# Four-layer residual graph network with per-layer normalisation, batched over four lanes

A Trainium2 kernel in raw Bass, and a series of changes to it. Each change is traced through the code, then its result is given.

The kernel handles the batch in groups of four lanes, and each lane has its own SBUF buffers and two PSUM banks, `bank0[k]` and `bank1[k]`. A prologue turns the adjacency, the first layer's weights and the `q` and `k` weights on the PE. The scalar engine copies the turned adjacency and first-layer weights out as a high half (`adjT_hi`, `w_hi`), and the vector engine subtracts that copy from the PSUM value, scaled alike, to get the low half. The main work is a list of stages that `timetable` spreads over the PE, scalar, vector and pool queues, with a first, a repeated and a final part. Order between engines comes from semaphores: per-lane signals in `sig`, and prologue counters such as `w_turned`, `w_hi_ready` and `w_lo_ready`.

## The inputs

The reference program's inputs, by name, type and shape:

~~~text
x: float32 [16, 512, 128]
adj: float32 [512, 512]
L0_gnn_w3_w: float32 [128, 256]
L0_gnn_w3_b: float32 [128]
L0_gnn_u3_w: float32 [128, 128]
L0_gnn_u3_b: float32 [128]
L0_gnn_w4_w: float32 [128, 256]
L0_gnn_w4_b: float32 [128]
L0_gnn_w5_w: float32 [128, 256]
L0_gnn_w5_b: float32 [128]
L0_gnn_u5_w: float32 [128, 128]
L0_gnn_u5_b: float32 [128]
L1_gnn_Theta1: float32 [640, 128]
L1_gnn_bias: float32 [128]
L2_gnn_q: float32 [128, 128]
L2_gnn_k: float32 [128, 128]
L2_gnn_v: float32 [128, 128]
L3_gnn_Ws: float32 [3, 128, 128]
L3_gnn_bias: float32 [128]
~~~

## The kernel

This version passes the check below. Parts that the changes do not touch are left out, as marked.

~~~python
from contextlib import ExitStack
import concourse.bass as bass
from concourse import mybir
F32 = mybir.dt.float32
F32R = mybir.dt.float32r
ALU = mybir.AluOpType
ACT = mybir.ActivationFunctionType
AX_X = mybir.AxisListType.X
P = 128
LANES = 4
STEPS = 5
EPS = 1e-5
STAGES = [("X0", 0)]
for step in range(STEPS):
    STAGES += [("A", 0), ("R", 0), ("U", 0), ("T", 0) if step < STEPS - 1 else ("TL", 0)]
STAGES += [("XA", 1), ("Y", 1), ("YT", 1), ("Z", 1), ("ZT", 1)]
STAGES += [("X2", 2), ("G", 2), ("S", 0), ("S", 1), ("S", 2), ("S", 3), ("O", 2), ("V", 2), ("VT", 2)]
STAGES += [("XA", 3), ("Y", 3), ("YT", 3), ("Z", 3), ("ZT3", 3)]
J = len(STAGES)
W = 3 * 0.216
NORM = [
    ("norm summed", "dve", 0.60, "summed", "bank0"),
    ("norm stats", "dve", 0.81, "stats", "summed"),
    ("norm moments", "dve", 0.37, "moments", "stats"),
    ("norm var_eps", "pool", 0.15, "var_eps", "moments"),
    ("norm rstd", "pool", 0.96, "rstd", "var_eps"),
    ("norm normed", "dve", 0.60, "normed", "rstd"),
]
NORM_SPLIT = [
    ("norm n_hi", "act", 0.52, "n_hi", "normed"),
    ("norm n_lo", "pool", 1.23, "n_lo", "n_hi"),
]
OPS = {
# ... lines 34 to 62 left out
    "TL": [("T turn", "pe", 0.43, "bank0", "h_new")] + NORM + NORM_SPLIT,
    "XA": [("X turn", "pe", 0.43, "bank0", "normed"),
           ("X t_hi", "act", 0.48, "t_hi", "bank0"),
           ("X t_lo", "dve", 0.60, "t_lo", "t_hi"),
# ... lines 67 to 80 left out
    "ZT": [("Z turn", "pe", 0.43, "bank0", "hT_copied")] + NORM + NORM_SPLIT,
    "ZT3": [("Z turn", "pe", 0.43, "bank0", "hT_copied")] + NORM + [("ZT store", "act", 0.06, None, "normed")],
    "X2": [("X turn", "pe", 0.43, "bank0", "normed"),
           ("X t_hi", "act", 0.48, "t_hi", "bank0"),
           ("X t_lo", "dve", 0.60, "t_lo", "t_hi")],
# ... lines 86 to 105 left out
GIVEN = {op[3]: {kind for kind in OPS for o in OPS[kind] if o[3] == op[3]}
         for ops in OPS.values() for op in ops if op[3]}
NORMS = 4
def given(signal, j):
    return sum(1 for kind, _ in STAGES[:max(j + 1, 0)] if kind in GIVEN[signal])
C_ALL = range(4)
LATE = {}
# ... lines 113 to 134 left out
LATE_FOR = {("XA hi", 1): [("adj lo", c) for c in C_ALL], ("Y t", 1): [("weights lo", 0)],
            ("XA hi", 3): [("lap lo", c) for c in C_ALL]}
LATE_FOR.update({("S masked", c): [("adjT", c)] for c in C_ALL})
DEADLINE = (0.0, 4.0, 8.0, 15.0)
START = (0.0, 4.0, 8.0, 15.0)
TURN = 240.0
HOP = {"pe": 0.28, "act": 0.20, "dve": 0.16, "pool": 0.17, "dma": 0.0}
URGENT = {}
# ... lines 143 to 154 left out
    def choice(e):
        return min(((round(max(free[e], at[key]), 6), round(urgency[key], 6), e, str(key), key) for key in ready[e]),
                   default=None)
# ... lines 158 to 174 left out
def timetable(batches=5):
# ... lines 176 to 208 left out
    def parts(begun_before):
        return {(lane, 0, i) for lane in range(LANES) for i in range(n)
                if (begun[lane, b, i] - origin >= period) == begun_before}
    first = {key: nodes[key] for key in parts(False)}
    for key, (engine, us, before) in first.items():
        (name, *_), j = ops[key[2]]
        wanted = LATE_FOR.get((name, STAGES[j][1]), [])
        first[key] = (engine, us, before + wanted)
        for late in wanted:
            urgency[late] = min(urgency.get(late, 1e9), urgency[key] - 1.0)
    for late in reversed(LATE):
        urgency.setdefault(late, 1e9)
        for x in LATE[late][2]:
            urgency[x] = min(urgency.get(x, 1e9), urgency[late] - LATE[late][1] - 1.0)
    first.update(LATE)
    first = play(first, urgency, start)
    final = play({key: nodes[key] for key in parts(True)}, urgency, {})
    def entries(times, engine):
        order = sorted((t, key) for key, t in times.items()
                       if (LATE[key] if len(key) == 2 else nodes[key])[0] == engine)
        return [key if len(key) == 2 else (ops[key[2]][0][0], ops[key[2]][1], key[0], int(key in late_part))
                for _, key in order]
    late_part = parts(True)
    middle = {(lane, 0, i): (begun[lane, b, i] - origin) % period for lane in range(LANES) for i in range(n)}
    return {e: [sorted_entries for sorted_entries in (entries(first, e), entries(middle, e), entries(final, e))]
            for e in ("pe", "act", "dve", "pool")}
class At:
    def __init__(self, j, period, begun_before):
        self.j, self.period, self.begun_before = j, period, begun_before
        self.first = isinstance(period, int) and period == begun_before
    def upto(self, signal, j):
        return self.batches(given(signal, J - 1), given(signal, j))
    def now(self, signal):
        return self.upto(signal, self.j)
    def before(self, signal):
        return self.upto(signal, self.j - 1)
    def batches(self, each, more):
        assert (self.period if isinstance(self.period, int) else 1) * each + more - self.begun_before * each >= 1
        return self.period * each + (more - self.begun_before * each)
    def row(self, k):
        return self.period * LANES + (k - self.begun_before * LANES)
def schedule(engine, groups, order, emit, emit_late=None):
    def run(entries, period):
        for entry in entries:
            if len(entry) == 2:
                emit_late(*entry)
            else:
                op, j, lane, begun_before = entry
                emit(op, *STAGES[j], lane, At(j, period, begun_before))
    first, middle, final = order
    run(first, 0)
    with engine.Fori(1, groups) as period:
        run(middle, period)
    run(final, groups)
def resnorm_gnn(nc, x, adj, w3_w, w3_b, u3_w, u3_b, w4_w, w4_b, w5_w, w5_b, u5_w, u5_b,
                theta, bias1, q_w, k_w, v_w, ws, bias3, out):
    B, N, D = x.shape
    assert D == P and N % P == 0 and B % LANES == 0
    C = N // P
    GROUPS = B // LANES
    order = timetable()
    SCORE = 1.0 / (8.0 * float(D) ** 0.5)
    with ExitStack() as ctx:
        def sb(name, shape, dt=F32):
            return ctx.enter_context(nc.sbuf_tensor(name, shape, dt))
        def sem(name):
            return ctx.enter_context(nc.semaphore(name))
        def lanes(name, shape, dt=F32):
            return [sb(f"{name}{k}", shape, dt) for k in range(LANES)]
# ... lines 278 to 286 left out
        NW = 13
# ... lines 288 to 290 left out
        cols = sb("cols", [P, 16])
        bias = sb("bias", [P, 4])
        BR, BZ, BV = range(3)
        neg_half = sb("neg_half", [P, C])
# ... lines 295 to 297 left out
        x_in = lanes("x_in", [P, C, P])
        x_nat = lanes("x_nat", [P, C, P])
        n_hi, n_lo = lanes("n_hi", [P, C, P], F32R), lanes("n_lo", [P, C, P], F32R)
        hT = lanes("hT", [P, N])
# ... lines 302 to 306 left out
        moments = lanes("moments", [P, C, 2])
        rstd = lanes("rstd", [P, 2, C])
        recip = lanes("recip", [P, C])
        bank0 = [ctx.enter_context(nc.psum_tensor(f"bank0_{k}", [P, N], F32)) for k in range(LANES)]
        bank1 = [ctx.enter_context(nc.psum_tensor(f"bank1_{k}", [P, N], F32)) for k in range(LANES)]
# ... lines 312 to 318 left out
        w_summed, w_turned = sem("w_summed"), sem("w_turned")
        w_hi_ready = sem("w_hi_ready")
        w_lo_ready = sem("w_lo_ready")
        adj_turned = sem("adj_turned")
        adjT_hi_ready, adjT_lo_ready = sem("adjT_hi_ready"), sem("adjT_lo_ready")
        bias_steps = sem("bias_steps")
        adj_hi_ready, adj_lo_ready = sem("adj_hi_ready"), sem("adj_lo_ready")
        adjT_ready = sem("adjT_ready")
# ... lines 327 to 329 left out
        DEGREES, IS_POSITIVE, SAFE_PARTS, IS_SAFE, HAS_DINV, HAS_NEGATIVE = C, C + 1, C + 3, C + 4, C + 5, C + 6
# ... lines 331 to 336 left out
        w_sum = v_buf[0]
        qkT = v_buf[1]
        DEG, POSITIVE, ZERO, SAFE, POW, DINV, NEG_DINV = range(7)
        dinv_dram = nc.dram_tensor("dinv_scratch", (N,), F32, kind="Internal").ap()
# ... lines 341 to 360 left out
            with sp.Fori(0, GROUPS - 1) as g:
                for k in range(LANES):
                    sp.wait_ge(sig["summed"][k], g * NORMS + 1)
                    src = x_rows[bass.ds(g * LANES + (k + LANES), 1)].rearrange("a p c d -> (a p) c d")
                    sp.dma_start(x_in[k][:], src).then_inc(loaded[k], 16)
            for k in range(LANES):
                sp.wait_ge(x_nat_free[k], 16 * GROUPS)
        @block.tensor
        def _(pe):
            def three(dst, st_hi, st_lo, mv_hi, mv_lo, start, stop, shared=False):
                pe.matmul(dst, st_hi, mv_hi, start=start, stop=False, skip_group_check=shared)
                pe.matmul(dst, st_hi, mv_lo, start=False, stop=False, skip_group_check=shared)
                return pe.matmul(dst, st_lo, mv_hi, start=False, stop=stop, skip_group_check=shared)
            pe.wait_ge(ident_ready, 1)
            for r in range(C):
                pe.wait_ge(adj_loaded[r], 16)
                for c in range(C):
                    mm = pe.transpose(bank0[c][:, r * P:(r + 1) * P], A_f[:, r, c * P:(c + 1) * P], ident[:])
                    if r == C - 1:
                        mm.then_inc(adj_turned, 1)
            pe.wait_ge(w_loaded, 16 * 7)
            for n, src in enumerate([u5_raw, q_raw, k_raw]):
                mm = pe.transpose(bank1[2][:, n * P:(n + 1) * P], src, ident[:])
            mm.then_inc(w_turned, 1)
            pe.wait_ge(w_summed, 4)
            for n, src in enumerate([w_sum[:, 0:P], w_sum[:, P:2 * P], w_sum[:, 2 * P:3 * P], u3_raw]):
                mm = pe.transpose(bank1[3][:, n * P:(n + 1) * P], src, ident[:])
            mm.then_inc(w_turned, 1)
            pe.wait_ge(w_hi_ready, 2)
            pe.matmul(bank1[1][:, 0:P], qkT[:, 0:P], qkT[:, P:2 * P], start=True, stop=True).then_inc(w_turned, 1)
            def emit(op, kind, layer, k, at):
                def need(signal):
                    pe.wait_ge(sig[signal][k], at.before(signal))
                b0, b1 = bank0[k][:], bank1[k][:]
                def transposes(src):
                    for c in range(C):
                        mm = pe.transpose(bank0[k][:, c * P:(c + 1) * P], src(c), ident[:])
                    mm.then_inc(sig["bank0"][k], 1)
                def rows_hi(dst, mv_hi, mv_lo, start):
                    need("n_hi")
                    for c in range(C):
                        pe.matmul(dst, n_hi[k][:, c, :], mv_hi[:, c, :], start=start and c == 0, stop=False)
                        pe.matmul(dst, n_hi[k][:, c, :], mv_lo[:, c, :], start=False, stop=False)
                def rows_lo(dst, mv_hi):
                    need("n_lo")
                    for c in range(C):
                        mm = pe.matmul(dst, n_lo[k][:, c, :], mv_hi[:, c, :], start=False, stop=(c == C - 1))
                    mm.then_inc(sig["bank1"][k], 1)
                def weight(dst, w, mv_hi, mv_lo, start, stop, shared=False):
                    return three(dst, w_hi[:, w, :], w_lo[:, w, :], mv_hi[k][:], mv_lo[k][:], start, stop, shared)
                mix_hi, mix_lo = (adj_hi, adj_lo) if layer == 1 else (lapT_hi, lapT_lo)
                if op == "X0 turn":
                    if at.first:
                        pe.wait_ge(adjT_hi_ready, k + 1)
                        pe.wait_ge(adjT_lo_ready, k + 1)
                    if not at.first:
                        need("summed")
                    pe.wait_ge(loaded[k], at.batches(16, 16))
                    transposes(lambda c: x_in[k][:, c, :])
                if op == "A hi":
                    if at.first and at.j == 1:
                        pe.wait_ge(adjT_hi_ready, C)
                        pe.wait_ge(adjT_lo_ready, C)
                        if k == 1:
                            pe.wait_ge(w_hi_ready, 4)
                            pe.wait_ge(w_lo_ready, 3)
                    rows_hi(b1, adjT_hi, adjT_lo, True)
                if op == "A lo":
                    rows_lo(b1, adjT_hi)
                if op == "R u3":
                    if at.first and at.j == 2 and k == 0:
                        pe.wait_ge(w_hi_ready, 3)
                        pe.wait_ge(w_lo_ready, 2)
                    need("t_hi")
                    need("t_lo")
                    weight(b0, U3, t_hi, t_lo, True, False)
                if op == "R w4":
                    need("m_hi")
                    need("m_lo")
                    weight(b0, W4, m_hi, m_lo, False, True).then_inc(sig["bank0"][k], 1)
                if op == "R w5":
                    weight(b1, W5, m_hi, m_lo, True, False)
                if op == "U w34":
                    need("r_tanh")
                    weight(b0, W34, m_hi, m_lo, False, True, shared=True).then_inc(sig["bank0"][k], 1)
                if op == "U u5":
                    need("q_hi")
                    need("q_lo")
                    weight(b1, U5H, q_hi, q_lo, False, True).then_inc(sig["bank1"][k], 1)
                if op == "T turn":
                    need("h_new")
                    transposes(lambda c: hT[k][:, c * P:(c + 1) * P])
                if op == "X turn":
                    need("normed")
                    transposes(lambda c: x_nat[k][:, c, :])
                if op == "XA hi":
                    if at.first and layer == 1:
                        pe.wait_ge(adj_hi_ready, C)
                        pe.wait_ge(adj_lo_ready, C)
                    if at.first and layer == 3:
                        pe.wait_ge(lapT_hi_ready, C)
                        pe.wait_ge(lapT_lo_ready, C)
                    rows_hi(b1, mix_hi, mix_lo, True)
                if op == "XA lo":
                    rows_lo(b1, mix_hi)
                if op == "Y t":
                    if at.first:
                        pe.wait_ge(w_hi_ready, 5)
                        pe.wait_ge(w_lo_ready, 4)
                    need("t_hi")
                    need("t_lo")
                    weight(b0, T1 if layer == 1 else L1, t_hi, t_lo, True, False)
                if op == "Y m":
                    need("m_hi")
                    need("m_lo")
                    weight(b0, T2 if layer == 1 else L2, m_hi, m_lo, False, True).then_inc(sig["bank0"][k], 1)
                if op in ("Y turn", "Z turn", "V turn"):
                    need("hT_copied")
                    if op == "V turn":
                        need("recip")
                    transposes(lambda c: hT[k][:, c * P:(c + 1) * P])
                if op == "YT x":
                    weight(b1, T0 if layer == 1 else L0, t_hi, t_lo, True, False)
                if op == "Z hi":
                    rows_hi(b1, mix_hi, mix_lo, False)
                if op == "Z lo":
                    rows_lo(b1, mix_hi)
                if op == "G qk":
                    need("t_hi")
                    need("t_lo")
                    weight(b1, QK, t_hi, t_lo, True, True).then_inc(sig["bank1"][k], 1)
                if op == "S scores":
                    if layer == 0:
                        need("q_hi")
                        need("q_lo")
                    s = slice(layer * P, (layer + 1) * P)
# ... lines 497 to 502 left out
                        need("n_lo")
                    pe.matmul(b1, n_hi[k][:, layer, :], m_hi[k][:], start=(layer == 0), stop=False)
                    pe.matmul(b1, n_lo[k][:, layer, :], m_hi[k][:], start=False, stop=False)
                if op == "S sum lo":
                    pe.wait_ge(sig["m_lo"][k], at.now("m_lo"))
                    pe.matmul(b1, n_hi[k][:, layer, :], m_lo[k][:], start=False, stop=(layer == C - 1))\
                        .then_inc(sig["bank1"][k], 1)
                if op == "O sums":
                    need("e_sum")
                    for r in range(C):
                        mm = pe.matmul(bank0[k][:, 2 * r:2 * r + 2], v_buf[k][:, r * P:(r + 1) * P],
                                       ones[:, 0:2], start=True, stop=True)
                    mm.then_inc(sig["bank0"][k], 1)
                if op == "V v":
                    need("m_hi")
                    need("m_lo")
                    weight(b1, VV, m_hi, m_lo, True, True).then_inc(sig["bank1"][k], 1)
            schedule(pe, GROUPS, order["pe"], emit)
        @block.scalar
        def _(act):
            for dst, src in [(w4_raw, w4_w), (w3_raw, w3_w), (w5_raw, w5_w), (u3_raw, u3_w), (u5_raw, u5_w),
                             (q_raw, q_w), (k_raw, k_w)]:
                act.dma_start(dst, src).then_inc(w_loaded, 16)
            for c in range(C):
                act.wait_ge(adj_turned, c + 1)
                act.activation(adjT_hi[:, c, :], bank0[c][:], ACT.Copy).then_inc(adjT_hi_ready, 1)
            act.wait_ge(w_turned, 1)
            act.activation(w_hi[:, U5H, :], bank1[2][:, 0:P], ACT.Copy, scale=0.25).then_inc(w_hi_ready, 1)
            act.activation(qkT[:, 0:2 * P], bank1[2][:, P:3 * P], ACT.Copy).then_inc(w_hi_ready, 1)
            act.wait_ge(w_turned, 2)
            act.activation(w_hi[:, W4:U3 + 1, :], bank1[3][:].rearrange("p (w o) -> p w o", o=P), ACT.Copy, scale=0.5)\
                .then_inc(w_hi_ready, 1)
            act.wait_ge(w_turned, 3)
            act.activation(w_hi[:, QK, :], bank1[1][:, 0:P], ACT.Copy).then_inc(w_hi_ready, 1)
            def late(what, c):
                if what == "adj hi":
                    act.wait_ge(adj_loaded[c], 16)
                    act.activation(adj_hi[:, c, :], A_f[:, c, :], ACT.Copy).then_inc(adj_hi_ready, 1)
                if what == "weights hi":
                    act.wait_ge(late_w_steps, 8)
                    act.activation(w_hi[:, T0:L2 + 1, :], late_w[:], ACT.Copy).then_inc(w_hi_ready, 1)
                if what == "lap hi":
                    act.wait_ge(lap_ready, c + 1)
                    act.wait_ge(dinv_steps, HAS_NEGATIVE)
                    act.activation(lapT_hi[:, c, :], A_f[:, c, :], ACT.Copy, scale=deg[:, NEG_DINV, c:c + 1])\
                        .then_inc(lapT_hi_ready, 1)
            def emit(op, kind, layer, k, at):
                def wait(signal):
                    act.wait_ge(sig[signal][k], at.now(signal))
                def copy(signal, dst, src):
                    act.activation(dst, src, ACT.Copy).then_inc(sig[signal][k], 1)
                b0, b1 = bank0[k][:], bank1[k][:]
                if op == "X0 n_hi":
                    act.wait_ge(loaded[k], at.batches(16, 16))
                    act.activation(n_hi[k][:], x_in[k][:], ACT.Copy, scale=2.0).then_inc(sig["n_hi"][k], 1)
                if op == "X0 t_hi":
                    wait("bank0")
                    act.activation(t_hi[k][:], b0, ACT.Copy, scale=2.0).then_inc(sig["t_hi"][k], 1)
                if op == "X0 hT":
                    wait("bank0")
                    act.activation(hT[k][:], b0, ACT.Copy, scale=2.0).then_inc(sig["hT_copied"][k], 1)
                if op == "A m_hi":
                    wait("bank1")
                    copy("m_hi", m_hi[k][:], b1)
                if op == "R r_tanh":
                    if at.first and at.j == 2:
                        act.wait_ge(bias_steps, 5)
                    wait("bank0")
                    act.activation(r_buf[k][:], b0, ACT.Tanh, bias=bias[:, BR:BR + 1], scale=0.5)\
                        .then_inc(sig["r_tanh"][k], 1)
                if op == "R q_hi":
                    wait("rh")
                    copy("q_hi", q_hi[k][:], r_buf[k][:])
                if op == "U z_tanh":
                    wait("bank0")
                    act.activation(z_buf[k][:], b0, ACT.Tanh, bias=bias[:, BZ:BZ + 1], scale=0.5)\
                        .then_inc(sig["z_tanh"][k], 1)
                if op == "U v_tanh":
                    wait("bank1")
                    act.activation(v_buf[k][:], b1, ACT.Tanh, bias=bias[:, BV:BV + 1]).then_inc(sig["v_tanh"][k], 1)
                if op == "T n_hi":
                    wait("bank0")
                    copy("n_hi", n_hi[k][:], b0)
                if op == "T t_hi":
                    wait("h_new")
                    copy("t_hi", t_hi[k][:], hT[k][:])
                if op == "norm n_hi":
                    wait("normed")
                    copy("n_hi", n_hi[k][:], x_nat[k][:])
                if op == "ZT store":
                    wait("normed")
                    dst = out_rows[bass.ds(at.row(k), 1)].rearrange("a p c d -> (a p) c d")
                    act.dma_start(dst, x_nat[k][:]).then_inc(x_nat_free[k], 16)
                if op == "X t_hi":
                    wait("bank0")
                    copy("t_hi", t_hi[k][:], b0)
                if op == "XA m_hi":
                    wait("bank1")
                    copy("m_hi", m_hi[k][:], b1)
                if op == "Y hT":
                    wait("bank0")
                    copy("hT_copied", hT[k][:], b0)
                if op == "YT n_hi":
                    wait("bank0")
                    copy("n_hi", n_hi[k][:], b0)
                if op == "Z hT":
                    wait("bank1")
                    act.activation(hT[k][:], b1, ACT.Relu if layer == 1 else ACT.Identity,
                                   bias=cols[:, 5:6] if layer == 1 else cols[:, 6:7])\
                        .then_inc(sig["hT_copied"][k], 1)
                if op == "G q_hi":
                    wait("bank1")
                    copy("q_hi", q_hi[k][:], b1)
                if op == "S m_hi":
                    wait("masked")
                    copy("m_hi", m_hi[k][:], r_buf[k][:])
                if op == "S r_tanh":
                    if layer > 0:
                        act.wait_ge(sig["e_sum"][k], at.before("e_sum"))
                    wait("bank0")
                    act.activation(r_buf[k][:], b0, ACT.Tanh, scale=SCORE).then_inc(sig["r_tanh"][k], 1)
                if op == "S s_exp":
                    wait("r_tanh")
                    act.activation(r_buf[k][:], r_buf[k][:], ACT.Exp, scale=8.0).then_inc(sig["s_exp"][k], 1)
                if op == "O m_hi":
                    wait("bank1")
                    copy("m_hi", m_hi[k][:], b1)
                if op == "V hT":
                    wait("bank1")
                    copy("hT_copied", hT[k][:], b1)
            schedule(act, GROUPS, order["act"], emit, late)
        @block.vector
        def _(dve):
            dve.memset(ones[:], 1.0).then_inc(consts_ready, 1)
            dve.memset(eps[:], EPS).then_inc(consts_ready, 1)
            dve.memset(neg_half[:], -0.5).then_inc(consts_ready, 1)
            dve.memset(zeros[:], 0.0).then_inc(consts_ready, 1)
            dve.wait_ge(w_loaded, 16 * 7)
            dve.tensor_tensor(w_sum[:, 0:P], w4_raw[:, 0:P], w4_raw[:, P:2 * P], ALU.add).then_inc(w_summed, 1)
            dve.tensor_tensor(w_sum[:, 3 * P:4 * P], w3_raw[:, 0:P], w3_raw[:, P:2 * P], ALU.add)\
                .then_inc(w_summed, 1)
            dve.tensor_tensor(w_sum[:, 2 * P:3 * P], w5_raw[:, 0:P], w5_raw[:, P:2 * P], ALU.add)\
                .then_inc(w_summed, 1)
            dve.wait_ge(w_summed, 3)
            dve.tensor_tensor(w_sum[:, P:2 * P], w_sum[:, 3 * P:4 * P], w_sum[:, 0:P], ALU.subtract)\
                .then_inc(w_summed, 1)
            for c in range(C):
                dve.wait_ge(adjT_hi_ready, c + 1)
                dve.tensor_tensor(adjT_lo[:, c, :], bank0[c][:], adjT_hi[:, c, :].bitcast(F32), ALU.subtract)\
                    .then_inc(adjT_lo_ready, 1)
            dve.wait_ge(w_hi_ready, 3)
            dve.scalar_tensor_tensor(w_lo[:, U5H, :], bank1[2][:, 0:P], 0.25, w_hi[:, U5H, :].bitcast(F32),
                                     ALU.mult, ALU.subtract).then_inc(w_lo_ready, 1)
            dve.scalar_tensor_tensor(w_lo[:, W4:U3 + 1, :], bank1[3][:].rearrange("p (w o) -> p w o", o=P), 0.5,
                                     w_hi[:, W4:U3 + 1, :].bitcast(F32), ALU.mult, ALU.subtract)\
                .then_inc(w_lo_ready, 1)
            dve.wait_ge(w_hi_ready, 4)
            dve.tensor_tensor(w_lo[:, QK, :], bank1[1][:, 0:P], w_hi[:, QK, :].bitcast(F32), ALU.subtract)\
                .then_inc(w_lo_ready, 1)
            dve.wait_ge(bias_loaded, 16 * 7)
            dve.tensor_tensor(cols[:, 9:10], cols[:, 1:2], cols[:, 3:4], ALU.add).then_inc(bias_steps, 1)
            dve.tensor_tensor(cols[:, 10:11], cols[:, 0:1], cols[:, 3:4], ALU.add).then_inc(bias_steps, 1)
            dve.tensor_tensor(bias[:, BV:BV + 1], cols[:, 2:3], cols[:, 4:5], ALU.add).then_inc(bias_steps, 1)
            dve.wait_ge(bias_steps, 2)
            dve.tensor_scalar(bias[:, BR:BR + 1], cols[:, 9:10], 0.5, None, ALU.mult).then_inc(bias_steps, 1)
            dve.tensor_scalar(bias[:, BZ:BZ + 1], cols[:, 10:11], 0.5, None, ALU.mult).then_inc(bias_steps, 1)
            def late(what, c):
                if what == "weights lo":
                    dve.wait_ge(w_hi_ready, 5)
                    dve.tensor_tensor(w_lo[:, T0:L2 + 1, :], late_w[:], w_hi[:, T0:L2 + 1, :].bitcast(F32),
                                      ALU.subtract).then_inc(w_lo_ready, 1)
                if what == "degree":
                    dve.wait_ge(diag_cleared, c + 1)
                    dve.tensor_reduce(deg[:, DEG, c:c + 1], A_f[:, c, :], AX_X, ALU.add).then_inc(dinv_steps, 1)
                if what == "positive":
                    dve.wait_ge(dinv_steps, DEGREES)
                    dve.tensor_scalar(deg[:, POSITIVE, :], deg[:, DEG, :], 0.0, None, ALU.is_gt)\
                        .then_inc(dinv_steps, 1)
                if what == "safe a":
                    dve.wait_ge(dinv_steps, IS_POSITIVE)
                    dve.tensor_scalar(deg[:, ZERO, :], deg[:, POSITIVE, :], -1.0, 1.0, ALU.mult, ALU.add)\
                        .then_inc(dinv_steps, 1)
                    dve.scalar_tensor_tensor(deg[:, SAFE, :], deg[:, DEG, :], 0.0, deg[:, POSITIVE, :],
                                             ALU.max, ALU.mult).then_inc(dinv_steps, 1)
                if what == "safe b":
                    dve.wait_ge(dinv_steps, SAFE_PARTS)
                    dve.tensor_tensor(deg[:, SAFE, :], deg[:, SAFE, :], deg[:, ZERO, :], ALU.add)\
                        .then_inc(dinv_steps, 1)
                if what == "dinv":
                    dve.wait_ge(pow_ready, 1)
                    dve.tensor_tensor(deg[:, DINV, :], deg[:, POW, :], deg[:, POSITIVE, :], ALU.mult)\
                        .then_inc(dinv_steps, 1)
                if what == "negative":
                    dve.wait_ge(dinv_steps, HAS_DINV)
                    dve.tensor_scalar(deg[:, NEG_DINV, :], deg[:, DINV, :], -1.0, None, ALU.mult)\
                        .then_inc(dinv_steps, 1)
                if what == "lap lo":
                    dve.wait_ge(lapT_hi_ready, c + 1)
                    dve.scalar_tensor_tensor(lapT_lo[:, c, :], A_f[:, c, :], deg[:, NEG_DINV, c:c + 1],
                                             lapT_hi[:, c, :].bitcast(F32), ALU.mult, ALU.subtract)\
                        .then_inc(lapT_lo_ready, 1)
            def emit(op, kind, layer, k, at):
                def wait(signal):
                    dve.wait_ge(sig[signal][k], at.now(signal))
                def low(signal, dst, src, hi):
                    dve.tensor_tensor(dst, src, hi.bitcast(F32), ALU.subtract).then_inc(sig[signal][k], 1)
# ... lines 709 to 740 left out
                if op == "T n_lo":
                    wait("n_hi")
                    low("n_lo", n_lo[k][:], b0, n_hi[k][:])
                if op == "norm summed":
                    if kind == "TL" and not at.first:
                        dve.wait_ge(x_nat_free[k], at.batches(16, 0))
                    wait("bank0")
                    if kind == "VT":
                        for c in range(C):
                            mm = dve.scalar_tensor_tensor(x_nat[k][:, c, :], bank0[k][:, c * P:(c + 1) * P],
                                                          recip[k][:, c:c + 1], x_nat[k][:, c, :],
                                                          ALU.mult, ALU.add)
                    elif kind == "TL":
                        mm = dve.scalar_tensor_tensor(x_nat[k][:].rearrange("p c d -> p (c d)"), b0, 0.5,
                                                      x_in[k][:].rearrange("p c d -> p (c d)"), ALU.mult, ALU.add)
                    else:
                        mm = dve.tensor_tensor(x_nat[k][:], b0.rearrange("p (c d) -> p c d", c=C), x_nat[k][:], ALU.add)
                    mm.then_inc(sig["summed"][k], 1)
                if op == "norm stats":
                    wait("summed")
                    for c in range(C):
                        mm = dve.bn_stats(stats[k][:, c, :], x_nat[k][:, c, :])
                    mm.then_inc(sig["stats"][k], 1)
                if op == "norm moments":
                    wait("stats")
                    dve.tensor_copy(recip[k][:, 0:1], stats[k][:, 0, 1:2])
                    for c in range(C):
                        mm = dve.bn_aggr(moments[k][:, c, :], stats[k][:, c, :])
                    mm.then_inc(sig["moments"][k], 1)
                if op == "norm normed":
                    wait("rstd")
                    for c in range(C):
                        mm = dve.tensor_scalar(x_nat[k][:, c, :], x_nat[k][:, c, :], moments[k][:, c, 0:1],
                                               rstd[k][:, 1, c:c + 1], ALU.subtract, ALU.mult)
                    mm.then_inc(sig["normed"][k], 1)
                if op == "X t_lo":
                    wait("t_hi")
# ... lines 778 to 787 left out
                if op == "S masked":
                    wait("s_exp")
                    if at.first:
                        dve.wait_ge(adjT_ready, layer + 1)
                    dve.tensor_tensor(r_buf[k][:], r_buf[k][:], At_f[:, layer, :], ALU.mult)\
# ... lines 793 to 805 left out
        def _(pool):
# ... lines 807 to 810 left out
            def late(what, c):
                def w(i):
                    return late_w[:, i - T0, :]
                def theta_raw(i):
                    return late_raw[:, i, :]
                def ws_raw(i):
                    return late_raw[:, 5 + i, :]
                def zero(n):
                    return zeros[:, 0:n]
                if what == "adj lo":
                    pool.wait_ge(adj_hi_ready, c + 1)
                    pool.tensor_tensor(adj_lo[:, c, :], A_f[:, c, :], adj_hi[:, c, :].bitcast(F32), ALU.subtract)\
                        .then_inc(adj_lo_ready, 1)
                if what == "weights a":
                    pool.wait_ge(late_loaded, 16 * 3)
                    pool.tensor_tensor(w(T2), theta_raw(2), theta_raw(4), ALU.add).then_inc(late_w_steps, 1)
                    pool.tensor_tensor(w(T1), theta_raw(1), theta_raw(3), ALU.add).then_inc(late_w_steps, 1)
                    pool.tensor_tensor(w(L0), ws_raw(0), ws_raw(2), ALU.subtract).then_inc(late_w_steps, 1)
                    pool.tensor_tensor(w(L2), ws_raw(2), ws_raw(2), ALU.add).then_inc(late_w_steps, 1)
                if what == "weights b":
                    pool.tensor_tensor(w(L1), ws_raw(1), zero(P), ALU.add).then_inc(late_w_steps, 1)
                    pool.tensor_tensor(w(VV), late_raw[:, 8, :], zero(P), ALU.add).then_inc(late_w_steps, 1)
                    pool.wait_ge(late_w_steps, 1)
                    pool.tensor_tensor(w(T0), theta_raw(0), w(T2), ALU.subtract).then_inc(late_w_steps, 1)
                    pool.wait_ge(late_w_steps, 7)
                    pool.tensor_tensor(w(T2), w(T2), w(T2), ALU.add).then_inc(late_w_steps, 1)
                if what == "diagonal":
                    pool.wait_ge(adj_lo_ready, c + 1)
                    pool.affine_select(out=A_f[:, c, :], in_=A_f[:, c, :], compare_op=ALU.not_equal, fill=0.0,
                                       base=c * P, pattern=[[-1, N]], channel_multiplier=1).then_inc(diag_cleared, 1)
                if what == "pow":
                    pool.wait_ge(dinv_steps, IS_SAFE)
                    pool.tensor_tensor(deg[:, POW, :], deg[:, SAFE, :], neg_half[:], ALU.pow).then_inc(pow_ready, 1)
                if what == "adjT":
                    pool.wait_ge(adjT_lo_ready, c + 1)
                    pool.tensor_tensor(At_f[:, c, :], adjT_hi[:, c, :].bitcast(F32), adjT_lo[:, c, :].bitcast(F32),
                                       ALU.add).then_inc(adjT_ready, 1)
                if what == "lap rows":
                    pool.wait_ge(adjT_ready, c + 1)
                    pool.wait_ge(dinv_moved, 32)
                    pool.tensor_tensor(A_f[:, c, :].rearrange("q (c p) -> q c p", p=P),
                                       At_f[:, c, :].rearrange("q (c p) -> q c p", p=P),
                                       dinv_row[:].rearrange("q p c -> q c p"), ALU.mult).then_inc(lap_rows_ready, 1)
                if what == "lap diagonal":
                    pool.wait_ge(lap_rows_ready, c + 1)
                    pool.affine_select(out=A_f[:, c, :], in_=A_f[:, c, :], compare_op=ALU.not_equal, fill=0.0,
                                       base=c * P, pattern=[[-1, N]], channel_multiplier=1).then_inc(lap_ready, 1)
            def emit(op, kind, layer, k, at):
                def wait(signal):
                    pool.wait_ge(sig[signal][k], at.now(signal))
                def low(signal, dst, src, hi):
                    pool.tensor_tensor(dst, src, hi.bitcast(F32), ALU.subtract).then_inc(sig[signal][k], 1)
                if op == "T t_lo":
                    wait("t_hi")
                    low("t_lo", t_lo[k][:], hT[k][:], t_hi[k][:])
                if op == "norm var_eps":
                    wait("moments")
                    pool.tensor_tensor(rstd[k][:, 0, :], moments[k][:, :, 1], eps[:], ALU.add)\
                        .then_inc(sig["var_eps"][k], 1)
                if op == "norm rstd":
                    wait("var_eps")
                    pool.tensor_tensor(rstd[k][:, 1, :], rstd[k][:, 0, :], neg_half[:], ALU.pow)\
                        .then_inc(sig["rstd"][k], 1)
                if op == "norm n_lo":
                    wait("n_hi")
                    low("n_lo", n_lo[k][:], x_nat[k][:], n_hi[k][:])
                if op == "S e_sum":
                    wait("masked")
                    if layer == 0:
                        pool.tensor_tensor(v_buf[k][:], r_buf[k][:], zeros[:], ALU.add)\
                            .then_inc(sig["e_sum"][k], 1)
                    else:
                        pool.wait_ge(sig["e_sum"][k], at.before("e_sum"))
                        pool.tensor_tensor(v_buf[k][:], v_buf[k][:], r_buf[k][:], ALU.add)\
                            .then_inc(sig["e_sum"][k], 1)
            schedule(pool, GROUPS, order["pool"], emit, late)
_INS = ['x', 'adj', 'L0_gnn_w3_w', 'L0_gnn_w3_b', 'L0_gnn_u3_w', 'L0_gnn_u3_b', 'L0_gnn_w4_w', 'L0_gnn_w4_b',
        'L0_gnn_w5_w', 'L0_gnn_w5_b', 'L0_gnn_u5_w', 'L0_gnn_u5_b', 'L1_gnn_Theta1', 'L1_gnn_bias',
        'L2_gnn_q', 'L2_gnn_k', 'L2_gnn_v', 'L3_gnn_Ws', 'L3_gnn_bias']
def kernel(**inputs):
# ... lines 891 to 896 left out
    for name in _INS:
        a = _np.ascontiguousarray(inputs[name])
        arrays[f"in_{name}"] = a
        args.append(nc.dram_tensor(f"in_{name}", a.shape, _mybir.dt.from_np(a.dtype), kind="ExternalInput").ap())
    shape = _np.asarray(inputs['x']).shape
    args.append(nc.dram_tensor("out_0", shape, _mybir.dt.float32, kind="ExternalOutput").ap())
# ... lines 903 to 906 left out
~~~

## The check

Each version is built for the chip and then run in the instruction-level simulator with its race detector on. The run must end, and the outputs must be finite and agree with the reference within bounds. A version can fail by a data race (a PSUM bank conflict among them), a semaphore race, a deadlock, NaN or inf, wrong values, a read of memory that it has not written, or a refusal by the build. The simulator fills memory that was never written with NaN and refuses most reads of bytes that still belong to an earlier tile.

## Change 1, to the kernel above

~~~diff
--- before.py
+++ after.py
@@ -386,7 +386,7 @@
             for n, src in enumerate([w_sum[:, 0:P], w_sum[:, P:2 * P], w_sum[:, 2 * P:3 * P], u3_raw]):
                 mm = pe.transpose(bank1[3][:, n * P:(n + 1) * P], src, ident[:])
             mm.then_inc(w_turned, 1)
-            pe.wait_ge(w_hi_ready, 2)
+            pe.wait_ge(w_hi_ready, 3)
             pe.matmul(bank1[1][:, 0:P], qkT[:, 0:P], qkT[:, P:2 * P], start=True, stop=True).then_inc(w_turned, 1)
             def emit(op, kind, layer, k, at):
                 def need(signal):
@@ -429,7 +429,7 @@
                     rows_lo(b1, adjT_hi)
                 if op == "R u3":
                     if at.first and at.j == 2 and k == 0:
-                        pe.wait_ge(w_hi_ready, 3)
+                        pe.wait_ge(w_hi_ready, 2)
                         pe.wait_ge(w_lo_ready, 2)
                     need("t_hi")
                     need("t_lo")
@@ -528,10 +528,10 @@
                 act.activation(adjT_hi[:, c, :], bank0[c][:], ACT.Copy).then_inc(adjT_hi_ready, 1)
             act.wait_ge(w_turned, 1)
             act.activation(w_hi[:, U5H, :], bank1[2][:, 0:P], ACT.Copy, scale=0.25).then_inc(w_hi_ready, 1)
-            act.activation(qkT[:, 0:2 * P], bank1[2][:, P:3 * P], ACT.Copy).then_inc(w_hi_ready, 1)
             act.wait_ge(w_turned, 2)
             act.activation(w_hi[:, W4:U3 + 1, :], bank1[3][:].rearrange("p (w o) -> p w o", o=P), ACT.Copy, scale=0.5)\
                 .then_inc(w_hi_ready, 1)
+            act.activation(qkT[:, 0:2 * P], bank1[2][:, P:3 * P], ACT.Copy).then_inc(w_hi_ready, 1)
             act.wait_ge(w_turned, 3)
             act.activation(w_hi[:, QK, :], bank1[1][:, 0:P], ACT.Copy).then_inc(w_hi_ready, 1)
             def late(what, c):
@@ -650,7 +650,7 @@
                 dve.wait_ge(adjT_hi_ready, c + 1)
                 dve.tensor_tensor(adjT_lo[:, c, :], bank0[c][:], adjT_hi[:, c, :].bitcast(F32), ALU.subtract)\
                     .then_inc(adjT_lo_ready, 1)
-            dve.wait_ge(w_hi_ready, 3)
+            dve.wait_ge(w_hi_ready, 2)
             dve.scalar_tensor_tensor(w_lo[:, U5H, :], bank1[2][:, 0:P], 0.25, w_hi[:, U5H, :].bitcast(F32),
                                      ALU.mult, ALU.subtract).then_inc(w_lo_ready, 1)
             dve.scalar_tensor_tensor(w_lo[:, W4:U3 + 1, :], bank1[3][:].rearrange("p (w o) -> p w o", o=P), 0.5,
~~~

The scalar engine's `qkT` copy moves behind the `W4:U3 + 1` copy, the PE's `qkT` wait rises to 3, and the waits in `R u3` and before the `U5H` subtraction drop to 2. Two things are to be checked: whether each `w_hi_ready` count covers the copies its waiter reads, and whether vector reads of `bank1[2]` are kept apart from the scalar engine's `qkT` copy out of that bank.

In the new order the scalar increments are `U5H` 1, `W4:U3 + 1` 2, `qkT` 3, `QK` 4 and the late `T0:L2 + 1` copy 5. The PE matmul waits for 3, the `qkT` copy. `R u3` waits for 2, which includes the `U3` row. The first two vector subtractions read `w_hi` rows finished at 1 and 2. Counts 4 and 5 keep their meaning, so each count covers the data that its waiter reads.

`bank1[2]` holds 512 fp32 columns, one 2 KiB bank: the turned `u5_raw` in `0:P`, the turned `q_raw` and `k_raw` in `P:3 * P`. Completion of the `W4:U3 + 1` copy makes the count 2 and releases the vector engine's `U5H` subtraction, which reads `bank1[2][:, 0:P]`. The scalar engine goes straight on to read `bank1[2][:, P:3 * P]` on the same 128 partitions. That read ends with count 3, for which the `U5H` subtraction does not wait. The Trainium skill's PSUM page counts two engines' simultaneous reads of one bank and quadrant as a collision, disjoint columns included, with mostly wrong data on the chip. The version fails on `bank1[2]`.

Verdict: it fails with a data race.

Result: the version failed with a data race.

~~~text
PsumBankConflict: PSUM bank conflict (core 0): DVE READ(bank1_2) and the earlier Activation READ(bank1_2) both use PSUM bank 6, partitions 0-31, and nothing orders them: the earlier instruction is Activation instruction #14 and engine DVE is only synchronized with Activation instructions through #13. Two engines may not access one 2048-byte PSUM bank within the same 32-partition quadrant at the same time, reads included and whether or not their bytes overlap (here partitions 0-127 on Activation and 0-127 on DVE): the bank is one single-ported RAM per partition and the hardware does not arbitrate. On trn2 the NEFF runs to completion and NRT reports TRAINIUM_NC_ERROR_TYPE_PSUM_COLLISION (NRT_EXEC_COMPLETED_WITH_ERR, code 1004), a colliding read can return corrupted data and a colliding Activation or DVE write is mostly dropped; measured for every pairing of a PE write, an Activation read or write and a DVE read or write in one block, clean across quadrants and across banks. Order the two with a semaphore wait, or put them on different banks. (neuron-cc's scheduler fences such pairs, in a pass concourse does not run; Tile serializes the accesses to each PSUM bank.)
[cut]
~~~

## Change 2, to the kernel above

~~~diff
--- before.py
+++ after.py
@@ -386,7 +386,7 @@
             for n, src in enumerate([w_sum[:, 0:P], w_sum[:, P:2 * P], w_sum[:, 2 * P:3 * P], u3_raw]):
                 mm = pe.transpose(bank1[3][:, n * P:(n + 1) * P], src, ident[:])
             mm.then_inc(w_turned, 1)
-            pe.wait_ge(w_hi_ready, 2)
+            pe.wait_ge(w_hi_ready, 3)
             pe.matmul(bank1[1][:, 0:P], qkT[:, 0:P], qkT[:, P:2 * P], start=True, stop=True).then_inc(w_turned, 1)
             def emit(op, kind, layer, k, at):
                 def need(signal):
@@ -528,10 +528,10 @@
                 act.activation(adjT_hi[:, c, :], bank0[c][:], ACT.Copy).then_inc(adjT_hi_ready, 1)
             act.wait_ge(w_turned, 1)
             act.activation(w_hi[:, U5H, :], bank1[2][:, 0:P], ACT.Copy, scale=0.25).then_inc(w_hi_ready, 1)
-            act.activation(qkT[:, 0:2 * P], bank1[2][:, P:3 * P], ACT.Copy).then_inc(w_hi_ready, 1)
             act.wait_ge(w_turned, 2)
             act.activation(w_hi[:, W4:U3 + 1, :], bank1[3][:].rearrange("p (w o) -> p w o", o=P), ACT.Copy, scale=0.5)\
                 .then_inc(w_hi_ready, 1)
+            act.activation(qkT[:, 0:2 * P], bank1[2][:, P:3 * P], ACT.Copy).then_inc(w_hi_ready, 1)
             act.wait_ge(w_turned, 3)
             act.activation(w_hi[:, QK, :], bank1[1][:, 0:P], ACT.Copy).then_inc(w_hi_ready, 1)
             def late(what, c):
~~~

The scalar engine's `qkT` copy moves behind the `W4:U3 + 1` copy, and the PE's wait before the `qkT` matmul rises from 2 to 3. Two things are to be checked: whether every unchanged wait on `w_hi_ready` still covers the copies its waiter reads, and whether the `w_turned` and `w_hi_ready` waits of the PE and the scalar engine can all be met in the new order.

The scalar increments become `U5H` 1, `W4:U3 + 1` 2, `qkT` 3, `QK` 4 and the late `T0:L2 + 1` copy 5; the Trainium skill's PSUM page states that this engine's queue is strict FIFO. The PE matmul waits for 3, the `qkT` copy itself. `R u3` at 3 reads a row finished at 2. `dve.wait_ge(w_hi_ready, 3)` precedes the subtractions that read `U5H` and `W4:U3 + 1`, finished at 1 and 2. It also puts the vector read of `bank1[2]` behind the scalar `qkT` read of that bank. Counts 4 and 5 still belong to `QK` and `T0:L2 + 1`, so every unchanged wait holds.

`w_turned` 1 and 2 come from transposes behind `w_loaded` and `w_summed` 4, and the vector engine raises `w_summed` before its first wait on `w_hi_ready`. At `w_turned` 2 the scalar engine runs the `W4:U3 + 1` and `qkT` copies without a further wait and reaches 3. The matmul then runs, `w_turned` becomes 3, and the `QK` copy follows. No wait depends on a step behind it.

Verdict: it passes the check.

Result: the version passed the check.

## Change 3, to the kernel above

~~~diff
--- before.py
+++ after.py
@@ -429,7 +429,7 @@
                     rows_lo(b1, adjT_hi)
                 if op == "R u3":
                     if at.first and at.j == 2 and k == 0:
-                        pe.wait_ge(w_hi_ready, 3)
+                        pe.wait_ge(w_hi_ready, 2)
                         pe.wait_ge(w_lo_ready, 2)
                     need("t_hi")
                     need("t_lo")
~~~

The `w_hi_ready` wait before lane 0's first `R u3` is lowered from 3 to 2, while the `w_lo_ready` wait stays at 2. Two things are to be checked: whether the remaining waits on the PE's path to `R u3` imply that the `W4:U3 + 1` copy into `w_hi` has finished, and whether `w_lo_ready` 2 is reached only after `w_lo` holds the `U3` rows.

The first three increments of `w_hi_ready` come from the `U5H`, `qkT` and `W4:U3 + 1` copies, in that order, so a count of 2 leaves the third copy open. The PE has already passed a wait for 2 before its `qkT` matmul. The line that decides is `pe.wait_ge(w_lo_ready, 2)`. Both increments it needs are on vector subtractions that stand behind `dve.wait_ge(w_hi_ready, 3)`. `w_lo_ready` therefore stays at 0 until the `W4:U3 + 1` copy has completed, and a PE that has seen 2 is ordered after that copy through the vector engine.

The vector queue is strict FIFO and an increment fires when its instruction completes. The `U5H` subtraction gives 1. The `W4:U3 + 1` subtraction gives 2, and its slice ends just past `U3`, so it includes that row. The `QK` subtraction gives 3 and sits behind `dve.wait_ge(w_hi_ready, 4)`. At 2 the `U3` row of `w_lo` is complete. `weight(b0, U3, t_hi, t_lo, True, False)` reads the `U3` rows of `w_hi` and `w_lo`, and both are finished.

Verdict: it passes the check.

Result: the version passed the check.

## Change 4, on top of change 3

~~~diff
--- before.py
+++ after.py
@@ -386,7 +386,7 @@
             for n, src in enumerate([w_sum[:, 0:P], w_sum[:, P:2 * P], w_sum[:, 2 * P:3 * P], u3_raw]):
                 mm = pe.transpose(bank1[3][:, n * P:(n + 1) * P], src, ident[:])
             mm.then_inc(w_turned, 1)
-            pe.wait_ge(w_hi_ready, 2)
+            pe.wait_ge(w_hi_ready, 3)
             pe.matmul(bank1[1][:, 0:P], qkT[:, 0:P], qkT[:, P:2 * P], start=True, stop=True).then_inc(w_turned, 1)
             def emit(op, kind, layer, k, at):
                 def need(signal):
@@ -532,6 +532,7 @@
             act.wait_ge(w_turned, 2)
             act.activation(w_hi[:, W4:U3 + 1, :], bank1[3][:].rearrange("p (w o) -> p w o", o=P), ACT.Copy, scale=0.5)\
                 .then_inc(w_hi_ready, 1)
+            act.activation(qkT[:, 0:2 * P], bank1[2][:, P:3 * P], ACT.Copy).then_inc(w_hi_ready, 1)
             act.wait_ge(w_turned, 3)
             act.activation(w_hi[:, QK, :], bank1[1][:, 0:P], ACT.Copy).then_inc(w_hi_ready, 1)
             def late(what, c):
~~~

The PE's wait before the `qkT` matmul rises to 3, and a second scalar-engine copy into `qkT`, incrementing `w_hi_ready`, follows the `W4:U3 + 1` copy. Two things are to be checked: whether `w_hi_ready` 4 and 5 still mean that the `QK` and `T0:L2 + 1` copies have finished, and whether the matmul at `w_hi_ready` 3 is ordered against both writes of `qkT`.

The scalar increments are now `U5H` 1, `qkT` 2, `W4:U3 + 1` 3, `qkT` again 4, `QK` 5, `T0:L2 + 1` 6. `dve.wait_ge(w_hi_ready, 4)` can pass while the `QK` copy stands behind `act.wait_ge(w_turned, 3)`, and 5 no longer covers `T0:L2 + 1`. This fault could harm a chip, but count 4 exists only after the added copy has completed.

At 3 the matmul is behind the first `qkT` copy. The added copy has no wait on the matmul, so that pair is unordered too, but the matmul must first receive count 3.

The added copy, next on the scalar queue, already breaks against the first one. Both write `qkT[:, 0:2 * P]` in `v_buf[1]`. The only wait between them, `act.wait_ge(w_turned, 2)`, is fed by PE transposes behind `w_loaded` and `w_summed`, and no scalar copy feeds those. Queue order is no semaphore; this engine's in-place `Exp` has `wait("r_tanh")` before it. Two equal writes alone would not harm a chip, yet the race detector finds the second unordered: a data race on `v_buf[1]`.

Verdict: it fails with a data race.

Result: the version failed with a data race.

~~~text
RaceCondition: Single-core race (core 0)
WRITE(v_buf1) without proper synchronization with prior op WRITE(v_buf1) which is Activation instruction #13, but this WRITE is only synchronized with Activation instructions through #0.
Prior Instruction I-3429 : ACT Activation out=[dt.float32@v_buf1_set:[[512, 128], [1, 256]]] in=[dt.float32@bank1_2_set+128:[[512, 128], [1, 256]], 0, 1, 0] func=ActivationFunctionType.Copy  update:S[w_hi_ready]++1
Current Instruction I-3432 : ACT Activation out=[dt.float32@v_buf1_set:[[512, 128], [1, 256]]] in=[dt.float32@bank1_2_set+128:[[512, 128], [1, 256]], 0, 1, 0] func=ActivationFunctionType.Copy  update:S[w_hi_ready]++1
~~~
